# A change to a kernel

A Trainium2 kernel in raw Bass. Each change is traced through the code before it is run; then its result is given, and at the end why.

## The inputs

The reference program's inputs, by name, type and shape:

~~~text
L0_attn_x: float32 [4, 2048, 512]
L0_attn_W_kv_down: float32 [512, 128]
L0_attn_W_k_up: float32 [128, 512]
L0_attn_W_v_up: float32 [128, 512]
L0_attn_W_q: float32 [512, 512]
L0_attn_W_q_rope: float32 [512, 32]
L0_attn_W_k_rope: float32 [128, 32]
L0_attn_W_o: float32 [512, 512]
L0_ffn_W_r: float32 [512, 512]
L0_ffn_W_k: float32 [512, 512]
L0_ffn_W_v: float32 [512, 512]
L0_ffn_mu_r: float32 [512]
L0_ffn_mu_k: float32 [512]
L0_c: float32 [4, 512]
L0_wmod: float32 [512, 3072]
~~~

## The kernel

This version passes the check below. Parts that the changes do not touch are left out, as marked.

~~~python
from contextlib import ExitStack
import concourse.bass as bass
from concourse import mybir
F32 = mybir.dt.float32
F32R = mybir.dt.float32r
BF16 = mybir.dt.bfloat16
ALU = mybir.AluOpType
ACT = mybir.ActivationFunctionType
AX_X = mybir.AxisListType.X
P = 128
NB, T, D = 4, 2048, 512
NH, HD, DR = 16, 32, 32
DC = 128
CH = 512
NCH = NB * T // CH
TCH = T // CH
NC = D // P
TB = CH // P
GH = P // HD
NG = NH // GH
NU = NG * NB
SCALE = (HD + DR) ** -0.5
# ... lines 23 to 26 left out
def waits(eng, *pairs):
    pairs = [(sem, v if isinstance(v, int) else eng.snap(v)) for sem, v in pairs]
    for sem, v in pairs:
        eng.wait_ge(sem, v)
def wait_alone(eng, sem, value, mark):
    eng.wait_ge(sem, value)
    eng.sem_inc(mark, 1)
def three_pass(mm, out, stat, mov, first=True, last=True):
    mm(out, stat[0], mov[0], start=first, stop=False)
    mm(out, stat[1], mov[0], start=False, stop=False)
    return mm(out, stat[0], mov[1], start=False, stop=last)
def setup(nc, keep, dram, scratch):
    with ExitStack() as ctx:
        sb = lambda n, s, d: ctx.enter_context(nc.sbuf_tensor("mod_" + n, s, d))
        sem = lambda n: ctx.enter_context(nc.semaphore("mod_" + n))
# ... lines 42 to 46 left out
        ps_col = ctx.enter_context(nc.psum_tensor("mod_ps_col", [P, 6 * NC, NB], F32))
        ps_row = ctx.enter_context(nc.psum_tensor("mod_ps_row", [NB, 2, D], F32))
# ... lines 49 to 52 left out
        block = ctx.enter_context(nc.Block())
# ... lines 54 to 62 left out
        def _(act):
            act.wait_ge(c_in, 16 * NC)
            nc.scalar.activation(e_t[:], c_t[:], ACT.Exp, scale=-1.0).then_inc(e_done, 1)
        @block.gpsimd
        def _(pool):
            pool.memset(keep["ident_f"][:], 0.0).then_inc(fill, 1)
            pool.memset(keep["ident_b"][:], 0.0).then_inc(fill, 1)
            pool.memset(keep["mask_kq"][:], 0.0).then_inc(fill, 1)
            pool.memset(keep["mask_qk"][:], 0.0).then_inc(fill, 1)
            pool.wait_ge(fill, 4)
            for name in ("ident_f", "ident_b"):
                pool.affine_select(out=keep[name][:], in_=keep[name][:], compare_op=ALU.not_equal, fill=1.0,
                                   base=0, pattern=[[-1, P]], channel_multiplier=1).then_inc(filled, 1)
            pool.affine_select(out=keep["mask_kq"][:], in_=keep["mask_kq"][:], compare_op=ALU.is_ge, fill=MASKED,
                               base=0, pattern=[[1, P]], channel_multiplier=-1).then_inc(filled, 1)
            pool.affine_select(out=keep["mask_qk"][:], in_=keep["mask_qk"][:], compare_op=ALU.is_ge, fill=MASKED,
                               base=0, pattern=[[-1, P]], channel_multiplier=1).then_inc(filled, 1)
        @block.vector
        def _(dve):
# ... lines 82 to 86 left out
            dve.memset(keep["minus_half"][:], -0.5)
            dve.memset(keep["ones32"][:], 1.0)
            link(dve.memset(keep["carry_flag"][:], 1.0))
            for n in range(0, NCH, TCH):
                dve.memset(keep["carry_flag"][:, n:n + 1], 0.0)
            dve.wait_ge(e_done, 1)
            link(dve.tensor_scalar(e_t[:], e_t[:], 1.0, None, ALU.add))
            link(dve.reciprocal(e_t[:], e_t[:]))
            dve.tensor_tensor(s_t[:], c_t[:], e_t[:], ALU.mult).then_inc(s_ready, 1)
            dve.wait_ge(col_ready, 1)
            for part, (idx, plus) in enumerate(((0, 0.0), (1, 1.0), (3, 0.0), (4, 1.0))):
                for b in range(NB):
                    dve.tensor_scalar(keep["mod"][:, part, :, b * TCH:(b + 1) * TCH],
                                      ps_col[:, idx * NC:(idx + 1) * NC, b:b + 1].broadcast_to([P, NC, TCH]),
                                      plus, None, ALU.add)
            dve.wait_ge(row_ready, 1)
            link(dve.tensor_copy(graw[:], ps_row[:]))
            link(dve.scalar_tensor_tensor(out=gabs[:], in0=graw[:], scalar=-1.0, in1=graw[:], op0=ALU.mult, op1=ALU.max))
            link(dve.tensor_scalar(graw[:], graw[:], 0.0, 2.0, ALU.is_ge, ALU.mult))
            link(dve.tensor_scalar(graw[:], graw[:], -1.0, None, ALU.add))
            dve.scalar_tensor_tensor(out=gate[:], in0=gabs[:], scalar=0.25, in1=graw[:],
                                     op0=ALU.max, op1=ALU.mult).then_inc(gate_ready, 1)
        @block.tensor
        def _(pe):
            pe.wait_ge(w_in, 16)
            pe.wait_ge(s_ready, 1)
            for i in range(6 * NC):
                for c in range(NC):
                    mm = pe.matmul(ps_col[:, i, :], wmod[:, c, i * P:(i + 1) * P], s_t[:, c, :],
                                   start=(c == 0), stop=(c == NC - 1))
            mm.then_inc(col_ready, 1)
            for j, part in enumerate((2, 5)):
                for c in range(NC):
                    mm = pe.matmul(ps_row[:, j, :], s_t[:, c, :], wmod[:, c, part * D:(part + 1) * D],
                                   start=(c == 0), stop=(c == NC - 1))
            mm.then_inc(row_ready, 1)
def projection(nc, keep, dram, scratch):
    with ExitStack() as ctx:
        sb = lambda n, s, d: ctx.enter_context(nc.sbuf_tensor("prj_" + n, s, d))
        sem = lambda n: ctx.enter_context(nc.semaphore("prj_" + n))
# ... lines 127 to 149 left out
        ps_t = ctx.enter_context(nc.psum_tensor("prj_ps_t", [P, NC, CH], F32))
        ps = ctx.enter_context(nc.psum_tensor("prj_ps_proj", [P, 4, CH], F32))
# ... lines 152 to 162 left out
        IDX = {g: i for i, g in enumerate(GRP)}
        USES = [len(range(s, NGRP, 4)) for s in range(4)]
        HI = {g: i + 1 for i, g in enumerate(["c", "q0", "q1", "q2", "q3", "k0", "k1", "k2", "k3"])}
# ... lines 166 to 174 left out
        sp_mark, dve_mark, pool_mark = sem("sp_mark"), sem("dve_mark"), sem("pool_mark")
        block = ctx.enter_context(nc.Block())
        @block.sync
        def _(sp):
# ... lines 179 to 198 left out
            def body(n, load_x, load_tab):
                if load_x:
                    wait_alone(sp, xn_ready, TB * (n + 1) + TB, sp_mark)
                    sp.dma_start(x_sb[:], x_v[n + 2]).then_inc(x_in, 16)
                wait_alone(sp, hi_ready, len(HI) * n + HI["q3"], sp_mark)
                sp.dma_start(to["q_hi"][n], as_f32(q[0][:])).then_inc(st_q, 16)
                wait_alone(sp, *was_taken("q3", n), sp_mark)
                wait_alone(sp, *was_taken("q2", n), sp_mark)
                wait_alone(sp, *was_taken("q1", n), sp_mark)
                wait_alone(sp, *was_taken("q0", n), sp_mark)
                sp.dma_start(to["q_lo"][n], as_f32(q[1][:])).then_inc(st_q, 16)
                wait_alone(sp, rot_hi, 2 * n + 2, sp_mark)
# ... lines 211 to 214 left out
                wait_alone(sp, rot_lo, 2 * n + 2, sp_mark)
                for j in range(2):
                    sp.dma_start(to_r[1][j][n], as_f32(rot[1][:, j, None, :]).broadcast_to([DR, NG, CH])).then_inc(st_r, 16)
                wait_alone(sp, hi_ready, len(HI) * n + HI["k3"], sp_mark)
                sp.dma_start(to["k_hi"][n], as_f32(k[0][:])).then_inc(st_k, 16)
                for g in ("k3", "k2", "k1", "k0"):
                    wait_alone(sp, *was_taken(g, n), sp_mark)
                sp.dma_start(to["k_lo"][n], as_f32(k[1][:])).then_inc(st_k, 16)
                for g in ("v0", "v1", "v2", "v3"):
                    wait_alone(sp, *was_taken(g, n), sp_mark)
# ... lines 225 to 232 left out
        def _(dve):
            for t in taken:
                dve.sem_inc(t, 1)
            dve.wait_ge(w_in, 16 * 10)
            for i, (raw, (hi, lo)) in enumerate(weights):
                dve.wait_ge(w_hi, i + 1)
                dve.tensor_tensor(lo[:], raw[:], as_f32(hi[:]), ALU.subtract).then_inc(w_lo, 1)
            def layernorm(n):
# ... lines 241 to 247 left out
                dve.tensor_scalar(veps[:], mv[:, :, 1], EPS, None, ALU.add).then_inc(veps_done, 1)
            def normalise(n, reuse):
                dve.wait_ge(rstd_done, n + 1)
                if reuse:
                    dve.wait_ge(t_ready, NC * n)
                for m in range(TB):
                    dve.tensor_scalar(xn[:, m, :], x_sb[:, m, :], mv[:, m, 0:1], rstd[:, m:m + 1],
                                      ALU.subtract, ALU.mult).then_inc(xn_ready, 1)
            def modulate(n, reuse):
                for c in range(NC):
# ... lines 258 to 260 left out
                    dve.tensor_scalar(h_f[:, c, :], ps_t[:, c, :], keep["mod"][:, 1, c, bass.ds(n, 1)],
                                      keep["mod"][:, 0, c, bass.ds(n, 1)], ALU.mult, ALU.add).then_inc(hf_ready, 1)
            def rotate(g, j, n, reuse):
# ... lines 264 to 267 left out
                dve.tensor_tensor(rot_a[:, j, :], ps[0:DR, b, :], rot_tab[0:DR, :], ALU.mult).then_inc(rot_mul, 1)
                dve.tensor_tensor(rot_b[:, j, :], ps[DR:2 * DR, b, :], rot_tab[DR:2 * DR, :], ALU.mult).then_inc(taken[b], 1)
# ... lines 270 to 273 left out
                dve.tensor_tensor(rot_f[:, j, :], rot_a[:, j, :], rot_b[:, j, :], ALU.add).then_inc(rot_sum, 1)
# ... lines 275 to 280 left out
            def body(n, nxt, reuse):
                rotate("qr", 0, n, reuse)
                low_part("c", ckv[1][:], ckv[0][:], n, None, 0)
                if nxt:
                    layernorm(n + 1)
                low_part("q0", q[1][:, 0, :], q[0][:, 0, :], n, st_q, 32)
                if nxt:
                    normalise(n + 1, True)
                for g in range(1, 3):
                    low_part(f"q{g}", q[1][:, g, :], q[0][:, g, :], n, st_q, 32)
                if nxt:
# ... lines 292 to 297 left out
            normalise(0, False)
# ... lines 299 to 304 left out
        def _(act):
            for s in (st_q, st_k, st_v, st_r):
                act.sem_inc(s, 1)
# ... lines 308 to 325 left out
            def body(n, nxt):
# ... lines 327 to 330 left out
                if nxt:
# ... lines 332 to 345 left out
        def _(pool):
            def inv_std(n):
                pool.wait_ge(veps_done, n + 1)
                pool.tensor_tensor(rstd[:], veps[:], keep["minus_half"][:], ALU.pow).then_inc(rstd_done, 1)
# ... lines 350 to 356 left out
            def body(n, nxt):
                low_rotary(0, n)
                if nxt:
# ... lines 360 to 368 left out
        def _(pe):
            mm = pe.matmul
            def transposes(n, reuse):
# ... lines 372 to 374 left out
                for c in range(NC):
                    for m in range(TB):
                        last = pe.transpose(ps_t[:, c, m * P:(m + 1) * P], xn[:, m, c * P:(c + 1) * P], keep["ident_f"][:])
                    last.then_inc(t_ready, 1)
            def over_channels(g, w, lo_col, width, n):
                pe.wait_ge(*bank_free(g, n))
                for c in range(NC):
                    last = three_pass(mm, ps[0:width, IDX[g] % 4, :],
                                      [a[:, c, lo_col:lo_col + width] for a in w], [a[:, c, :] for a in h],
                                      first=(c == 0), last=(c == NC - 1))
                last.then_inc(grp_ready, 1)
            def from_latent(g, stat, mov, width, n):
                pe.wait_ge(*bank_free(g, n))
                three_pass(mm, ps[0:width, IDX[g] % 4, :], stat, mov).then_inc(grp_ready, 1)
            def body(n, nxt):
# ... lines 390 to 394 left out
                if nxt:
                    transposes(n + 1, True)
                over_channels("q3", w_q, 3 * P, P, n)
                pe.wait_ge(*was_taken("c", n))
                from_latent("kr", [a[:] for a in w_kr], [a[:] for a in ckv], 2 * DR, n)
                for g in range(NG):
                    from_latent(f"k{g}", [a[:, 0, g * P:(g + 1) * P] for a in w_up], [a[:] for a in ckv], P, n)
                for m in range(TB):
                    from_latent(f"v{m}", [a[:, m * P:(m + 1) * P] for a in ckv], [a[:, 1, :] for a in w_up], P, n)
            pe.wait_ge(w_lo, len(weights))
            transposes(0, False)
            with pe.Fori(0, NCH - 1) as n:
                body(n, True)
            body(NCH - 1, False)
STEPS = [TB * (j + 1) for j in range(TCH)]
# ... lines 410 to 442 stand in the diff
        sb = lambda n, s, d: ctx.enter_context(nc.sbuf_tensor("att_" + n, s, d))
        sem = lambda n: ctx.enter_context(nc.semaphore("att_" + n))
        k_a = sb("k_a", [P, GH, T], F32R)
        k_b = sb("k_b", [2 * HD + 1, GH, T], F32R)
        q_a = [sb(f"q_a{j}", [P, GH, CH], F32R) for j in range(TCH)]
# ... lines 448 to 460 stand in the diff
        v_in = [sem(f"v_in{j}") for j in range(TCH)]
        m_in = [sem(f"m_in{j}") for j in range(TCH)]
        scores_ready = sem("scores_ready")
        probs_ready = sem("probs_ready")
        pv_done = sem("pv_done")
# ... lines 466 to 471 stand in the diff
        max_ready = sem("max_ready")
        ones_ready = sem("ones_ready")
        PLAN = max_schedule()
# ... lines 475 to 504 stand in the diff
            return NPIECE * (u - 1 if j < 2 else u) + NAHEAD + ORDER.index((j, "turn")) + 1
        sp_mark, dve_mark, pool_mark = sem("sp_mark"), sem("dve_mark"), sem("pool_mark")
        block = ctx.enter_context(nc.Block())
        @block.sync
        def _(sp):
            heads = {a: scratch[a].rearrange("n (h r) t -> n r h t", h=GH) for a in ("q_hi", "q_lo", "k_hi", "k_lo")}
            def rotary(a, i):
                return scratch[a][i][:, None, :].broadcast_to([DR, GH, CH])
            def load_q(u, j):
                i = TCH * u + j
                for row, src in ((0, heads["q_hi"][i]), (HD, rotary("qr_hi", i)),
                                 (2 * HD, heads["q_hi"][i]), (3 * HD, rotary("qr_hi", i))):
                    sp.dma_start(as_f32(q_a[j][row:row + HD, :, :]), src).then_inc(q_in[j], 16)
                for row, src in ((0, heads["q_lo"][i]), (HD, rotary("qr_lo", i))):
                    sp.dma_start(as_f32(q_b[j][row:row + HD, :, :]), src).then_inc(q_in[j], 16)
            def load_k(u, j):
                i = TCH * u + j
                for row, src in ((0, heads["k_hi"][i]), (HD, rotary("kr_hi", i)),
                                 (2 * HD, heads["k_lo"][i]), (3 * HD, rotary("kr_lo", i))):
                    sp.dma_start(as_f32(k_a[row:row + HD, :, j * CH:(j + 1) * CH]), src).then_inc(k_in[j], 16)
                for row, src in ((0, heads["k_hi"][i]), (HD, rotary("kr_hi", i))):
                    sp.dma_start(as_f32(k_b[row:row + HD, :, j * CH:(j + 1) * CH]), src).then_inc(k_in[j], 16)
            def load_v(u, j):
                sp.dma_start(v[:, j, :, :], scratch["v"][TCH * u + j]).then_inc(v_in[j], 16)
            def place_max(u, j):
                wait_alone(sp, piece_taken, turned(u, j), sp_mark)
                sp.dma_start(as_f32(q_b[j][2 * HD:2 * HD + 1, :, :]).rearrange("o h (r t) -> o (h r) t", t=P),
                             as_f32(neg_max[:, j, :])).then_inc(m_in[j], 16)
            def store_o(u, j):
                wait_alone(sp, o_ready, TCH * u + j + 2, sp_mark)
                sp.dma_start(scratch["o"][TCH * u + j], o_sb[:]).then_inc(o_stored, 16)
            def body(u, nxt):
                for j in range(TCH - 1):
# ... lines 538 to 549 stand in the diff
                        if j == 1:
                            place_max(u + 1, 0)
                    load_q(u + 1, TCH - 1)
                store_o(u, TCH - 1)
                if nxt:
                    place_max(u + 1, 1)
            for j in range(TCH):
                load_k(0, j)
                load_q(0, j)
                load_v(0, j)
            place_max(0, 0)
            place_max(0, 1)
            with sp.Fori(0, NU - 1) as u:
                body(u, True)
            body(NU - 1, False)
# ... lines 565 to 582 stand in the diff
                act.wait_ge(o_ready, TCH * u + j + 1)
                act.copy(o_raw[:], ps_o[:]).then_inc(o_copied, 1)
            def body(u):
                for j in range(TCH):
                    for i in range(STEPS[j]):
                        exponentials(u, j, i)
                        if i == 0 and j:
                            take_output(u, j - 1)
                take_output(u, TCH - 1)
            with act.Fori(0, NU) as u:
                body(u)
        @block.vector
# ... lines 595 to 601 stand in the diff
                    j, seq, bank = item[0], NPIECE * u + place + n, (place + n) % MBANKS
                    dve.wait_ge(piece_ready, seq + 1)
                    if item[1] == "turn":
# ... lines 605 to 615 stand in the diff
                                      ALU.max).then_inc(piece_taken, 1)
# ... lines 617 to 643 stand in the diff
                        place += len(part)
                        if n < len(extra):
                            extra[n]()
            maxima(0, AHEAD, 0)
            with dve.Fori(0, NU - 1) as u:
                body(u, True)
# ... lines 650 to 670 stand in the diff
        def _(pe):
            mm = pe.matmul
            pe.sem_inc(pv_done, RING)
            pe.wait_ge(ones_ready, 1)
            def loads(u):
                return 6 * 16 * (u + 1)
# ... lines 677 to 693 stand in the diff
                    if kc == 0:
                        pe.wait_ge(q_in[j], loads(u))
                    pe.wait_ge(k_in[kc], loads(u))
                width = CH if kc < j else (r + 1) * P
                last = mm(ps_m[:, bank, 0:width], q_a[j][:, hh, r * P:(r + 1) * P], k_a[:, hh, kc * CH:kc * CH + width],
                          start=True, stop=(kc < j))
                if kc == j:
# ... lines 701 to 740 stand in the diff
                    parts = [lambda hh=hh: scores(u, j, i, hh) for hh in range(GH) if s < NSTEP]
                    if before:
                        parts.append(lambda: weighted_values(u, *before))
                    items = kept_items(s, nxt)
# ... lines 745 to 752 stand in the diff
            with pe.Fori(0, NU - 1) as u:
                body(u, True)
            body(NU - 1, False)
def feedforward(nc, keep, dram, scratch, out):
    with ExitStack() as ctx:
        sb = lambda n, s, d: ctx.enter_context(nc.sbuf_tensor("ffn_" + n, s, d))
        sem = lambda n: ctx.enter_context(nc.semaphore("ffn_" + n))
        pair = lambda n, s: (sb(n + "_hi", s, F32R), sb(n + "_lo", s, F32R))
        w_o, w_r, w_k, w_v = (pair(n, [P, NC, D]) for n in ("w_o", "w_r", "w_k", "w_v"))
        mu = sb("mu", [P, 2, NC], F32)
        gate = sb("gate", [P, NB, 2, D], F32)
        att_f = sb("att_f", [P, NG, CH], F32)
        att = pair("att", [P, NG, CH])
        x_sb = sb("x_sb", [P, TB, D], F32)
        x1 = sb("x1", [P, TB, D], F32)
# ... lines 768 to 779 left out
        ps_t = ctx.enter_context(nc.psum_tensor("ffn_ps_t2", [P, NC, CH], F32))
        ps = ctx.enter_context(nc.psum_tensor("ffn_ps_ffn", [P, 4, CH], F32))
# ... lines 782 to 797 left out
        IDX = {g: i for i, g in enumerate(GRP)}
        def skipped(g, n):
            return 1 if isinstance(n, int) and n == NCH - 1 and g[0] in "kv" else 0
# ... lines 801 to 806 left out
        def o_ready(m, n):
            return (grp_ready, m + 1) if isinstance(n, int) and n == 0 else ready(f"o{m}", n - 1)
        def o_taken(m, n):
            return (taken[m], 1) if isinstance(n, int) and n == 0 else was_taken(f"o{m}", n - 1)
        sp_mark, dve_mark, pool_mark = sem("sp_mark"), sem("dve_mark"), sem("pool_mark")
        block = ctx.enter_context(nc.Block())
        @block.sync
        def _(sp):
# ... lines 815 to 821 left out
            for i, name in enumerate(("w_o", "w_r", "w_k", "w_v")):
# ... lines 823 to 833 left out
            def body(n, ahead):
                if ahead:
                    wait_alone(sp, att_lo, NG * (n + 2), sp_mark)
                    sp.dma_start(att_f[:], att_v[n + 2]).then_inc(att_in, 16)
                    wait_alone(sp, x1_ready, TB * (n + 2), sp_mark)
                    sp.dma_start(x_sb[:], x_v[n + 2]).then_inc(x_in, 16)
                wait_alone(sp, y_ready, TB * n + TB + 1, sp_mark)
# ... lines 841 to 847 left out
        def _(dve):
            dve.sem_inc(x1_copied, 1)
            dve.sem_inc(y_ready, 1)
# ... lines 851 to 853 left out
            for i, w in enumerate((w_r, w_k, w_v)):
# ... lines 855 to 858 left out
            def attention_out(n):
                b = n // TCH
                dve.wait_ge(x1_copied, TB * n + 1)
                for m in range(TB):
                    dve.wait_ge(*o_ready(m, n))
                    dve.tensor_tensor(x1[:, m, :], ps[:, m, :], gate[:, bass.ds(b, 1), 0, :].rearrange("p o d -> p (o d)"),
                                      ALU.mult).then_inc(taken[m], 1)
            def layernorm(n):
# ... lines 867 to 873 left out
                dve.tensor_scalar(veps[:], mv[:, :, 1], EPS, None, ALU.add).then_inc(veps_done, 1)
            def normalise(n):
                dve.wait_ge(rstd_done, n + 1)
                for m in range(TB):
                    dve.tensor_scalar(xn[:, m, :], x1[:, m, :], mv[:, m, 0:1], rstd[:, m:m + 1],
                                      ALU.subtract, ALU.mult).then_inc(xn_ready, 1)
            def modulate(n, reuse):
# ... lines 881 to 883 left out
                dve.tensor_scalar(h2[:, :, 0:1], h2[:, :, CH:CH + 1], keep["carry_flag"][:, bass.ds(n, 1)], None,
                                  ALU.mult).then_inc(carry_ready, 1)
                dve.wait_ge(carry_ready, n + 2)
                for c in range(NC):
                    dve.wait_ge(t_ready, NC * n + c + 1)
                    dve.tensor_scalar(h2[:, c, 1:1 + CH], ps_t[:, c, :], keep["mod"][:, 3, c, bass.ds(n, 1)],
                                      keep["mod"][:, 2, c, bass.ds(n, 1)], ALU.mult, ALU.add).then_inc(h2_ready, 1)
            def mix(n, c):
# ... lines 892 to 894 left out
                for j in range(2):
                    dve.scalar_tensor_tensor(out=mix_f[:, c % 2, j, :], in0=diff[:, c, :], scalar=mu[:, j, c:c + 1],
                                             in1=h2[:, c, 0:CH], op0=ALU.mult, op1=ALU.add).then_inc(mix_ready, 1)
            def mix_low(n, c):
                for j, dst in enumerate((mix_r, mix_k)):
# ... lines 900 to 907 left out
            def value_out(n, m):
                dve.wait_ge(*ready(f"v{m}", n))
                dve.wait_ge(gate_ready, TB * n + m + 1)
                dve.tensor_tensor(gate_r[:, m, :], ps[:, m, :], gate_r[:, m, :], ALU.mult).then_inc(taken[m], 1)
            def body(n, nxt):
                if nxt:
# ... lines 914 to 917 left out
                if nxt:
                    normalise(n + 1)
                    modulate(n + 1, True)
                for c in range(NC):
                    value_out(n, c)
                    if nxt:
# ... lines 924 to 926 left out
                if nxt:
# ... lines 928 to 930 left out
            normalise(0)
# ... lines 932 to 939 left out
        def _(act):
            act.sem_inc(y_stored, 1)
            act.wait_ge(w_in, 16)
            act.copy(w_o[0][:], att_f[:]).then_inc(w_hi, 1)
            for i, w in enumerate((w_r, w_k, w_v)):
# ... lines 945 to 950 left out
            def mix_high(n):
                for c in range(NC):
                    for j, dst in enumerate((mix_r, mix_k)):
# ... lines 954 to 963 left out
            def body(n, nxt):
                if nxt:
# ... lines 966 to 980 left out
                if nxt:
# ... lines 982 to 988 left out
        def _(pool):
# ... lines 990 to 993 left out
            def residual(n):
                for m in range(TB):
                    pool.wait_ge(x_in, 16 * n + 16)
                    pool.wait_ge(*o_taken(m, n))
                    pool.tensor_tensor(x1[:, m, :], x1[:, m, :], x_sb[:, m, :], ALU.add).then_inc(x1_ready, 1)
            def inv_std(n):
                pool.wait_ge(veps_done, n + 1)
                pool.tensor_tensor(rstd[:], veps[:], keep["minus_half"][:], ALU.pow).then_inc(rstd_done, 1)
# ... lines 1002 to 1006 left out
            def body(n, nxt):
                b = n // TCH
                if nxt:
                    low_attention(n + 1)
                for m in range(TB):
                    wait_alone(pool, *was_taken(f"r{m}", n), pool_mark)
                    pool.tensor_tensor(gate_r[:, m, :], gate_r[:, m, :],
                                       gate[:, bass.ds(b, 1), 1, :].rearrange("p o d -> p (o d)"), ALU.mult).then_inc(gate_ready, 1)
                if nxt:
# ... lines 1016 to 1020 left out
                if nxt:
                    shift(n + 1)
                for m in range(TB):
                    pool.wait_ge(*was_taken(f"v{m}", n))
                    pool.wait_ge(x1_copied, TB * n + m + 2)
                    pool.tensor_tensor(x1_kept[:, m, :], x1_kept[:, m, :], gate_r[:, m, :], ALU.add).then_inc(y_ready, 1)
# ... lines 1027 to 1035 left out
        def _(pe):
            mm = pe.matmul
            def token_rows(g, act_pair, w, m, n):
                pe.wait_ge(*bank_free(g, n))
                for c in range(NC):
                    last = three_pass(mm, ps[:, m, :], [a[:, c, m * P:(m + 1) * P] for a in act_pair],
                                      [a[:, c, :] for a in w], first=(c == 0), last=(c == NC - 1))
                last.then_inc(grp_ready, 1)
            def attention_out(n, reuse):
                pe.wait_ge(att_lo, NG * n + NG)
                for m in range(TB):
                    if reuse:
                        pe.wait_ge(*bank_free(f"o{m}", n - 1))
                    for c in range(NG):
                        last = three_pass(mm, ps[:, m, :], [a[:, c, m * P:(m + 1) * P] for a in att],
                                          [a[:, c, :] for a in w_o], first=(c == 0), last=(c == NG - 1))
                    last.then_inc(grp_ready, 1)
            def transposes(n, reuse):
# ... lines 1054 to 1056 left out
                for c in range(NC):
                    for m in range(TB):
                        last = pe.transpose(ps_t[:, c, m * P:(m + 1) * P], xn[:, m, c * P:(c + 1) * P], keep["ident_f"][:])
                    last.then_inc(t_ready, 1)
            def keys(m, n):
                pe.wait_ge(*bank_free(f"k{m}", n))
                for c in range(NC):
                    last = three_pass(mm, ps[:, m, :], [a[:, c, m * P:(m + 1) * P] for a in w_k],
                                      [a[:, c, :] for a in mix_k], first=(c == 0), last=(c == NC - 1))
                last.then_inc(grp_ready, 1)
            def body(n, nxt):
# ... lines 1068 to 1070 left out
                if nxt:
# ... lines 1072 to 1074 left out
                if nxt:
# ... lines 1076 to 1079 left out
            for i in range(3):
                pe.wait_ge(w_in, 16 * (i + 2))
                pe.wait_ge(w_lo, i + 1)
                for c in range(NC):
                    for m in range(NC):
                        last = pe.transpose(ps_t[:, c, m * P:(m + 1) * P], att_f[:, m, c * P:(c + 1) * P], keep["ident_f"][:])
                    last.then_inc(w_turned, 1)
# ... lines 1087 to 1092 left out
def rope_table():
    import numpy as np
    inv_freq = (np.float32(1.0) / np.float32(10000.0) ** (np.arange(0, DR, 2, dtype=np.float32) / np.float32(DR))).astype(np.float32)
    angle = np.outer(np.arange(T, dtype=np.float32), inv_freq).astype(np.float32).T
# ... lines 1097 to 1100 left out
def adaln_block(nc, dram, out):
# ... lines 1102 to 1109 left out
    with ExitStack() as ctx:
        sb = lambda n, s, d: ctx.enter_context(nc.sbuf_tensor(n, s, d))
        keep = {
            "ident_f": sb("ident_f", [P, P], F32), "ident_b": sb("ident_b", [P, P], BF16),
            "mask_kq": sb("mask_kq", [P, P], BF16), "mask_qk": sb("mask_qk", [P, P], BF16),
            "ones32": sb("ones32", [P, HD], F32), "minus_half": sb("minus_half", [P, TB], F32),
# ... lines 1116 to 1118 left out
        setup(nc, keep, dram, scratch)
        projection(nc, keep, dram, scratch)
        attention(nc, keep, scratch)
        feedforward(nc, keep, dram, scratch, out)
# ... lines 1123 to 1128 left out
def kernel(**inputs):
# ... lines 1130 to 1135 left out
    for short, name in _INS.items():
# ... lines 1137 to 1142 left out
    out = nc.dram_tensor("out_dram", (NB, T, D), _mybir.dt.float32, kind="ExternalOutput").ap()
# ... lines 1144 to 1146 left out
~~~

## The check

Each version is built for the chip and then run in the instruction-level simulator with its race detector on. The run must end, and the outputs must be finite and agree with the reference within bounds. A version can fail by a data race, a semaphore race, a deadlock, NaN or inf, wrong values, a read of memory that it has not written, or a refusal by the build. The simulator fills memory that was never written with NaN and refuses most reads of bytes that still belong to an earlier tile.

## Change 1, to the kernel above

~~~diff
--- before.py
+++ after.py
@@ -410,33 +410,31 @@
 FIRST = [sum(STEPS[:j]) for j in range(TCH)]
 NSTEP = sum(STEPS)
 RING = 4
+SBANKS = 3
 MBANKS = 3
-DVE_SHARES = ([(0, 1), 2, 3], [], [(3, 4), 7, 10], [(2, 3), 5, 6, 8, 11])
-def sum_shares():
-    dve, pool = [], []
-    for j in range(TCH):
-        mine = [x if isinstance(x, tuple) else (x,) for x in DVE_SHARES[j]]
-        left = [i for i in range(STEPS[j]) if all(i not in x for x in mine)]
-        dve += [(j, x) for x in mine]
-        pool += [(j, x) for x in ([tuple(left[:2])] + [(i,) for i in left[2:]] if left else [])]
-    return dve, pool
+SHARE_OF = ("TTTT", "GGGGTGGG", "GGGTGGGTGGGG", "GGVVGVGTGGTGGGGG")
+def step_width(s):
+    j = max(j for j in range(TCH) if FIRST[j] <= s)
+    return CH - max(0, s - FIRST[j] - TB * j) * P
+def sum_shares(who):
+    out = []
+    for j, owners in enumerate(SHARE_OF):
+        mine = [i for i, o in enumerate(owners) if o == who]
+        if mine:
+            out += [(j, (mine[0], mine[1]))] + [(j, (i,)) for i in mine[2:]]
+    return out
 def max_pieces(j):
-    return [(j, hh, r, kc) for hh in range(GH) for r in range(TB) for kc in range(j + 1)]
-def spread(items, steps):
-    out, done = {}, 0
-    for i, s in enumerate(steps):
-        upto = len(items) * (i + 1) // len(steps)
-        out[s] = items[done:upto]
-        done = upto
-    return out
+    return [(j, hh, r, kc) for kc in range(j + 1) for hh in range(GH) for r in range(TB)]
 def max_schedule():
     plan = {s: [] for s in range(NSTEP + 1)}
-    for j, steps, turn in ((2, range(0, 9), 10), (3, range(9, 21), 22), (0, range(31, 34), 35), (1, range(34, NSTEP), NSTEP)):
-        for s, items in spread(max_pieces(j), steps).items():
-            plan[s] += items
+    for j, steps, turn in ((2, range(0, 10), 11), (3, range(10, 22), 23), (0, range(30, 33), 34), (1, range(33, NSTEP), NSTEP)):
+        items, seen, done = max_pieces(j), 0, 0
+        for s in steps:
+            seen += step_width(s)
+            upto = len(items) * seen // sum(map(step_width, steps))
+            plan[s] += items[done:upto]
+            done = upto
         plan[turn].append((j, "turn"))
-    for j in range(TCH):
-        plan[min(FIRST[j] + STEPS[j] + 1, NSTEP)].append((j, "den"))
     return plan
 def attention(nc, keep, scratch):
     with ExitStack() as ctx:
@@ -448,13 +446,14 @@
         q_b = [sb(f"q_b{j}", [2 * HD + 1, GH, CH], F32R) for j in range(TCH)]
         v = sb("v", [P, TCH, TB, P], F32)
         probs = [sb(f"probs{i}", [P, GH, CH], F32) for i in range(RING)]
-        sums = {"dve": sb("sum_dve", [P, GH, CH], F32), "pool": sb("sum_pool", [P, GH, CH], F32)}
+        sum_v, sum_g = (sb(n, [P, GH, CH], F32) for n in ("sum_v", "sum_g"))
         piece_max = sb("piece_max", [P, TCH, GH * TB, TCH], F32)
         row_max = sb("row_max", [P, TCH, GH * TB], F32)
         neg_max = sb("neg_max", [GH * TB, TCH, P], F32R)
         o_raw, rden, o_sb = (sb(n, [P, CH], F32) for n in ("o_raw", "rden", "o_sb"))
-        ps_s = [ctx.enter_context(nc.psum_tensor(f"att_ps_s{i}", [P, 2, CH], F32)) for i in range(2)]
+        ps_s = [ctx.enter_context(nc.psum_tensor(f"att_ps_s{i}", [P, CH], F32)) for i in range(SBANKS)]
         ps_o = ctx.enter_context(nc.psum_tensor("att_ps_o", [P, CH], F32))
+        ps_d = ctx.enter_context(nc.psum_tensor("att_ps_d", [P, CH], F32))
         ps_m = ctx.enter_context(nc.psum_tensor("att_ps_m", [P, MBANKS, CH], F32))
         q_in = [sem(f"q_in{j}") for j in range(TCH)]
         k_in = [sem(f"k_in{j}") for j in range(TCH)]
@@ -466,6 +465,8 @@
         sum_dve = sem("sum_dve")
         sum_pool = sem("sum_pool")
         o_copied = sem("o_copied")
+        den_ready = sem("den_ready")
+        rden_ready = sem("rden_ready")
         o_ready = sem("o_ready")
         o_stored = sem("o_stored")
         piece_ready, piece_taken = sem("piece_ready"), sem("piece_taken")
@@ -475,30 +476,26 @@
         ORDER = [item for s in range(NSTEP + 1) for item in PLAN[s]]
         AHEAD = max_pieces(0) + [(0, "turn")] + max_pieces(1) + [(1, "turn")]
         NPIECE = len(ORDER)
-        assert NPIECE % MBANKS == 0 and NSTEP % RING == 0
+        assert NSTEP % RING == 0
         NAHEAD = len(AHEAD)
-        SHARES = dict(zip(("dve", "pool"), sum_shares()))
-        COUNT = {"dve": lambda j, x: 4 if (j, x) == (0, (0, 1)) else 2, "pool": lambda j, x: 1}
-        done, per_unit = {}, {}
-        for eng in ("dve", "pool"):
-            total = 0
-            for j, x in SHARES[eng]:
-                total += COUNT[eng](j, x)
-                for i in x:
-                    done[j, i] = (eng, total)
-            per_unit[eng] = total
-        sum_sem = {"dve": sum_dve, "pool": sum_pool}
+        SHARES = {who: sum_shares(who) for who in "VG"}
+        SUM_SEM, SUM_PER = {"V": sum_dve, "G": sum_pool}, {"V": 2, "G": 1}
+        PER_UNIT = {who: SUM_PER[who] * len(SHARES[who]) for who in "VG"}
+        def heads_ready(u, s, hh):
+            return GH * (NSTEP * u + s) + hh + 1 + SBANKS
         def summed(u, j, i):
-            eng, total = done[j, i]
-            return sum_sem[eng], per_unit[eng] * (u + 1) + total
-        def all_summed(u, j):
-            return [(sum_sem[e], per_unit[e] * (u + 1) + max(done[j, i][1] for i in range(STEPS[j]) if done[j, i][0] == e))
-                    for e in owners(j)]
-        def owners(j):
-            return sorted({done[j, i][0] for i in range(STEPS[j])})
+            who = SHARE_OF[j][i]
+            at = next(n for n, (jj, steps) in enumerate(SHARES[who]) if jj == j and i in steps)
+            return SUM_SEM[who], PER_UNIT[who] * (u + 1) + SUM_PER[who] * (at + 1)
+        CLOSED = [j for j in range(TCH) if set(SHARE_OF[j]) != {"T"}]
+        def denominators_ready(u, j):
+            if j not in CLOSED:
+                return pv_done, NSTEP * u + FIRST[j] + STEPS[j] + RING
+            return den_ready, len(CLOSED) * u + CLOSED.index(j) + 2
+        DEN_AT = {min(FIRST[j] + STEPS[j] + 1, NSTEP): j for j in range(TCH)}
         STEP_OF = [(j, i) for j in range(TCH) for i in range(STEPS[j])]
         def kept_items(s, nxt):
-            return [it for it in PLAN[s] if nxt or it[0] >= 2 or it[1] == "den"]
+            return [it for it in PLAN[s] if nxt or it[0] >= 2]
         def turned(u, j):
             if isinstance(u, int) and u == 0 and j < 2:
                 return AHEAD.index((j, "turn")) + 1
@@ -538,12 +535,12 @@
                     if j >= 1:
                         place_max(u, j + 1)
                     if nxt:
-                        wait_alone(sp, scores_ready, 2 * NSTEP * u + 2 * (FIRST[j] + STEPS[j]), sp_mark)
+                        wait_alone(sp, scores_ready, GH * (NSTEP * u + FIRST[j] + STEPS[j]), sp_mark)
                         load_q(u + 1, j)
                     store_o(u, j)
                 if nxt:
                     for j in range(TCH):
-                        wait_alone(sp, scores_ready, 2 * NSTEP * u + 2 * (FIRST[TCH - 1] + TB * (j + 1)), sp_mark)
+                        wait_alone(sp, scores_ready, GH * (NSTEP * u + FIRST[TCH - 1] + TB * (j + 1)), sp_mark)
                         load_k(u + 1, j)
                         wait_alone(sp, pv_done, NSTEP * u + FIRST[TCH - 1] + TB * (j + 1) + RING, sp_mark)
                         load_v(u + 1, j)
@@ -565,18 +562,20 @@
             sp.wait_ge(o_stored, 16 * NU * TCH + 1)
         @block.scalar
         def _(act):
-            act.sem_inc(probs_ready, 1)
+            act.sem_inc(probs_ready, SBANKS)
             act.sem_inc(o_copied, 1)
             def exponentials(u, j, i):
                 s = FIRST[j] + i
                 c0 = max(0, i - TB * j) * P
-                pv_old = NSTEP * u + s + 1
-                sem_old, sum_old = summed(u if s >= RING else u - 1, *STEP_OF[(s - RING) % NSTEP])
-                for hp in range(2):
-                    act.wait_ge(scores_ready, 2 * NSTEP * u + 2 * s + hp + 1)
-                    if hp == 0:
-                        waits(act, (pv_done, pv_old), (sem_old, sum_old))
-                    act.activation(probs[s % RING][:, 2 * hp:2 * hp + 2, c0:CH], ps_s[hp][:, :, c0:CH], ACT.Exp,
+                old = (s - RING) % NSTEP
+                for hh in range(GH):
+                    act.wait_ge(scores_ready, GH * (NSTEP * u + s) + hh + 1)
+                    if hh == 0:
+                        need = [(pv_done, NSTEP * u + s + 1)]
+                        if SHARE_OF[STEP_OF[old][0]][STEP_OF[old][1]] != "T":
+                            need.append(summed(u if s >= RING else u - 1, *STEP_OF[old]))
+                        waits(act, *need)
+                    act.activation(probs[s % RING][:, hh, c0:CH], ps_s[(GH * s + hh) % SBANKS][:, c0:CH], ACT.Exp,
                                    scale=SCALE).then_inc(probs_ready, 1)
             def take_output(u, j):
                 act.wait_ge(pv_done, NSTEP * u + FIRST[j] + STEPS[j] + RING)
@@ -595,7 +594,8 @@
         def _(dve):
             dve.sem_inc(o_ready, 1)
             dve.sem_inc(o_stored, 1)
-            dve.sem_inc(sum_dve, per_unit["dve"])
+            dve.sem_inc(sum_dve, PER_UNIT["V"])
+            dve.sem_inc(rden_ready, 1)
             dve.memset(as_f32(k_b[2 * HD:2 * HD + 1, :, :]), 1.0).then_inc(ones_ready, 1)
             def maxima(u, items, place):
                 for n, item in enumerate(items):
@@ -605,11 +605,6 @@
                         dve.tensor_scalar(neg_max[:, j, :], ps_m[0:GH * TB, bank, 0:P], -1.0, None,
                                           ALU.mult).then_inc(piece_taken, 1)
                         continue
-                    if item[1] == "den":
-                        dve.reciprocal(rden[:], ps_m[:, bank, :]).then_inc(piece_taken, 1)
-                        waits(dve, (piece_taken, seq + 1), (o_copied, TCH * u + j + 2), (o_stored, 16 * (TCH * u + j) + 1))
-                        dve.tensor_tensor(o_sb[:], o_raw[:], rden[:], ALU.mult).then_inc(o_ready, 1)
-                        continue
                     _, hh, r, kc = item
                     width = CH if kc < j else (r + 1) * P
                     dve.tensor_reduce(piece_max[:, j, hh * TB + r, kc:kc + 1], ps_m[:, bank, 0:width], AX_X,
@@ -617,27 +612,32 @@
                     if item == max_pieces(j)[-1]:
                         dve.wait_ge(piece_taken, seq + 1)
                         dve.tensor_reduce(row_max[:, j, :], piece_max[:, j, :, 0:j + 1], AX_X, ALU.max).then_inc(max_ready, 1)
-            def sum_halves(u, j, steps):
-                def half(hp):
-                    acc = sums["dve"][:, 2 * hp:2 * hp + 2, :]
-                    s = FIRST[j] + steps[-1]
-                    c0 = max(0, steps[-1] - TB * j) * P
-                    new = probs[s % RING][:, 2 * hp:2 * hp + 2, :]
-                    dve.wait_ge(probs_ready, 2 * NSTEP * u + 2 * s + hp + 2)
-                    if len(steps) == 2:
-                        first = probs[(FIRST[j] + steps[0]) % RING][:, 2 * hp:2 * hp + 2, :]
-                        dve.tensor_tensor(acc[:, :, c0:CH], first[:, :, c0:CH], new[:, :, c0:CH], ALU.add).then_inc(sum_dve, 1)
-                        if c0:
-                            dve.tensor_copy(acc[:, :, 0:c0], first[:, :, 0:c0]).then_inc(sum_dve, 1)
-                    else:
-                        dve.wait_ge(sum_dve, summed(u, j, steps[0])[1] - 2)
-                        dve.tensor_tensor(acc[:, :, c0:CH], acc[:, :, c0:CH], new[:, :, c0:CH], ALU.add).then_inc(sum_dve, 1)
-                return [lambda hp=hp: half(hp) for hp in range(2)]
+            def normalise(u, j):
+                dve.wait_ge(*denominators_ready(u, j))
+                dve.reciprocal(rden[:], ps_d[:]).then_inc(rden_ready, 1)
+                waits(dve, (rden_ready, TCH * u + j + 2), (o_copied, TCH * u + j + 2), (o_stored, 16 * (TCH * u + j) + 1))
+                dve.tensor_tensor(o_sb[:], o_raw[:], rden[:], ALU.mult).then_inc(o_ready, 1)
+            def add_up(u, j, steps, hp):
+                acc = sum_v[:, 2 * hp:2 * hp + 2, :]
+                s = FIRST[j] + steps[-1]
+                c0 = CH - step_width(s)
+                new = probs[s % RING][:, 2 * hp:2 * hp + 2, c0:CH]
+                dve.wait_ge(probs_ready, heads_ready(u, s, 2 * hp + 1))
+                if len(steps) == 2:
+                    first = probs[(FIRST[j] + steps[0]) % RING][:, 2 * hp:2 * hp + 2, :]
+                    dve.tensor_tensor(acc, first, new, ALU.add).then_inc(sum_dve, 1)
+                else:
+                    dve.wait_ge(sum_dve, summed(u, j, steps[0])[1] - 2)
+                    dve.tensor_tensor(acc[:, :, c0:CH], acc[:, :, c0:CH], new, ALU.add).then_inc(sum_dve, 1)
             def body(u, nxt):
                 place = NAHEAD
-                halves = {FIRST[j] + x[-1] + 1: sum_halves(u, j, x) for j, x in SHARES["dve"]}
+                shares = {FIRST[j] + x[-1] + 1: (j, x) for j, x in SHARES["V"]}
                 for s in range(NSTEP + 1):
-                    items, extra = kept_items(s, nxt), halves.get(s, [])
+                    items, extra = kept_items(s, nxt), []
+                    if s in shares:
+                        extra = [lambda hp=hp: add_up(u, *shares[s], hp) for hp in range(2)]
+                    if s in DEN_AT:
+                        extra.append(lambda: normalise(u, DEN_AT[s]))
                     for n in range(len(extra) + 1):
                         part = items[len(items) * n // (len(extra) + 1):len(items) * (n + 1) // (len(extra) + 1)]
                         maxima(u, part, place)
@@ -650,21 +650,20 @@
             body(NU - 1, False)
         @block.gpsimd
         def _(pool):
-            pool.sem_inc(sum_pool, per_unit["pool"])
-            acc = sums["pool"]
+            pool.sem_inc(sum_pool, PER_UNIT["G"])
+            pool.sem_inc(den_ready, 1)
             def body(u):
-                for j, steps in SHARES["pool"]:
+                for j, steps in SHARES["G"]:
                     s = FIRST[j] + steps[-1]
-                    c0 = max(0, steps[-1] - TB * j) * P
-                    new = probs[s % RING]
-                    pool.wait_ge(probs_ready, 2 * NSTEP * u + 2 * s + 3)
+                    c0 = CH - step_width(s)
+                    new = probs[s % RING][:, :, c0:CH]
+                    pool.wait_ge(probs_ready, heads_ready(u, s, GH - 1))
                     if len(steps) == 2:
-                        before = ORDER.index((j - 1, "den")) + 1 if j > 1 else 0
-                        pool.wait_ge(piece_ready, NPIECE * u + NAHEAD + before)
-                        pool.tensor_tensor(acc[:], probs[(FIRST[j] + steps[0]) % RING][:], new[:], ALU.add).then_inc(sum_pool, 1)
+                        pool.wait_ge(den_ready, len(CLOSED) * u + CLOSED.index(j) + 1)
+                        pool.tensor_tensor(sum_g[:], probs[(FIRST[j] + steps[0]) % RING][:], new, ALU.add).then_inc(sum_pool, 1)
                     else:
                         pool.wait_ge(sum_pool, summed(u, j, steps[0])[1] - 1)
-                        pool.tensor_tensor(acc[:, :, c0:CH], acc[:, :, c0:CH], new[:, :, c0:CH], ALU.add).then_inc(sum_pool, 1)
+                        pool.tensor_tensor(sum_g[:, :, c0:CH], sum_g[:, :, c0:CH], new, ALU.add).then_inc(sum_pool, 1)
             with pool.Fori(0, NU) as u:
                 body(u)
         @block.tensor
@@ -677,17 +676,11 @@
             def maximum(unit, item, place, u):
                 j, seq, bank = item[0], NPIECE * unit + place, place % MBANKS
                 if place >= MBANKS:
-                    pe.wait_ge(piece_taken, seq - MBANKS + 1)
+                    used = max(p for p in range(NAHEAD, NAHEAD + NPIECE) if p % MBANKS == bank) - NPIECE
+                    pe.wait_ge(piece_taken, NPIECE * unit + (max(place - MBANKS, used) if place < NAHEAD + MBANKS else place - MBANKS) + 1)
                 if item[1] == "turn":
                     pe.wait_ge(max_ready, TCH * u + j + 1)
                     pe.transpose(ps_m[0:GH * TB, bank, 0:P], row_max[:, j, :], keep["ident_f"][:]).then_inc(piece_ready, 1)
-                    return
-                if item[1] == "den":
-                    waits(pe, *all_summed(unit, j))
-                    for e in owners(j):
-                        last = over_keys(ps_m[:, bank, :], lambda hh: keep["ones32"][:], sums[e],
-                                         start=(e == owners(j)[0]), stop=(e == owners(j)[-1]))
-                    last.then_inc(piece_ready, 1)
                     return
                 _, hh, r, kc = item
                 if hh == 0 and r == 0:
@@ -701,40 +694,57 @@
                     last = mm(ps_m[:, bank, width - P:width], keep["ident_b"][:], keep["mask_qk"][:], start=False, stop=True)
                 last.then_inc(piece_ready, 1)
             def scores(u, j, i, hh):
-                s, hp = FIRST[j] + i, hh // 2
+                s = FIRST[j] + i
+                at, bank = GH * s + hh, (GH * s + hh) % SBANKS
                 c0 = max(0, i - TB * j) * P
-                if hh % 2 == 0:
-                    need = [(probs_ready, 2 * NSTEP * u + max(2 * s + hp - 2, -1) + 2)]
-                    if i == 0 and hh == 0:
-                        need.append((m_in[j], 16 * u + 16))
-                    if i == TB * j and hh == 0:
-                        need.append((k_in[j], loads(u)))
-                    waits(pe, *need)
-                out = ps_s[hp][:, hh % 2, c0:CH]
+                used = at - SBANKS if at >= SBANKS else max(k for k in range(GH * NSTEP) if k % SBANKS == bank) - GH * NSTEP
+                need = [(probs_ready, GH * NSTEP * u + used + 1 + SBANKS)]
+                if i == 0 and hh == 0:
+                    need.append((m_in[j], 16 * u + 16))
+                if i == TB * j and hh == 0:
+                    need.append((k_in[j], loads(u)))
+                waits(pe, *need)
+                out = ps_s[bank]
                 diagonal = i >= TB * j
-                mm(out, k_a[:, hh, i * P:(i + 1) * P], q_a[j][:, hh, c0:CH], start=True, stop=False)
-                last = mm(out, k_b[:, hh, i * P:(i + 1) * P], q_b[j][:, hh, c0:CH], start=False, stop=not diagonal)
+                mm(out[:, c0:CH], k_a[:, hh, i * P:(i + 1) * P], q_a[j][:, hh, c0:CH], start=True, stop=False)
+                last = mm(out[:, c0:CH], k_b[:, hh, i * P:(i + 1) * P], q_b[j][:, hh, c0:CH], start=False, stop=not diagonal)
                 if diagonal:
-                    last = mm(ps_s[hp][:, hh % 2, c0:c0 + P], keep["ident_b"][:], keep["mask_kq"][:], start=False, stop=True)
-                if hh % 2:
-                    last.then_inc(scores_ready, 1)
+                    last = mm(out[:, c0:c0 + P], keep["ident_b"][:], keep["mask_kq"][:], start=False, stop=True)
+                last.then_inc(scores_ready, 1)
             def over_keys(out, stat, mov, start, stop, c0=0):
                 for hh in range(GH):
                     last = mm(out[hh * HD:(hh + 1) * HD, c0:CH], stat(hh), mov[:, hh, c0:CH],
                               start=start, stop=stop, skip_group_check=True)
                 return last
+            ones = lambda hh: keep["ones32"][:]
             def weighted_values(u, j, i):
                 s = FIRST[j] + i
-                pe.wait_ge(probs_ready, 2 * NSTEP * u + 2 * s + 3)
+                c0 = max(0, i - TB * j) * P
+                pe.wait_ge(probs_ready, heads_ready(u, s, GH - 1))
                 if i == 0:
                     pe.wait_ge(o_copied, TCH * u + j + 1)
                 if i == TB * j:
                     pe.wait_ge(v_in[j], 16 * u + 16)
-                over_keys(ps_o, lambda hh: v[:, i // TB, i % TB, hh * HD:(hh + 1) * HD], probs[s % RING], start=(i == 0),
-                          stop=(i == STEPS[j] - 1), c0=max(0, i - TB * j) * P).then_inc(pv_done, 1)
+                last = over_keys(ps_o, lambda hh: v[:, i // TB, i % TB, hh * HD:(hh + 1) * HD], probs[s % RING],
+                                 start=(i == 0), stop=(i == STEPS[j] - 1), c0=c0)
+                if SHARE_OF[j][i] == "T":
+                    first = i == SHARE_OF[j].index("T")
+                    if first:
+                        pe.wait_ge(rden_ready, TCH * u + j + 1)
+                    last = over_keys(ps_d, ones, probs[s % RING], start=first,
+                                     stop=(j not in CLOSED and i == STEPS[j] - 1), c0=c0)
+                last.then_inc(pv_done, 1)
+            def close_denominators(u, j):
+                if "T" not in SHARE_OF[j]:
+                    pe.wait_ge(rden_ready, TCH * u + j + 1)
+                owners = [o for o in "VG" if o in SHARE_OF[j]]
+                waits(pe, *[summed(u, j, SHARE_OF[j].rindex(o)) for o in owners])
+                for o in owners:
+                    last = over_keys(ps_d, ones, {"V": sum_v, "G": sum_g}[o],
+                                     start=("T" not in SHARE_OF[j] and o == owners[0]), stop=(o == owners[-1]))
+                last.then_inc(den_ready, 1)
             def body(u, nxt):
                 place = NAHEAD
-                unit_of = lambda it: u if it[0] >= 2 or it[1] == "den" else u + 1
                 before = None
                 for s in range(NSTEP + 1):
                     j, i = STEP_OF[s] if s < NSTEP else (TCH, 0)
@@ -745,8 +755,10 @@
                     for n, part in enumerate(parts):
                         part()
                         for it in items[len(items) * n // len(parts):len(items) * (n + 1) // len(parts)]:
-                            maximum(u, it, place, unit_of(it))
+                            maximum(u, it, place, u if it[0] >= 2 else u + 1)
                             place += 1
+                    if DEN_AT.get(s) in CLOSED:
+                        close_denominators(u, DEN_AT[s])
                     before = (j, i)
             for place, item in enumerate(AHEAD):
                 maximum(0, item, place, 0)
~~~

### Trace

1. Hunks in order.
 - Schedule: `SHARE_OF` and `step_width` replace `DVE_SHARES`; `max_pieces` now runs kc outermost; `max_schedule` gets new ranges and loses the "den" items.
 - Buffers: `sum_v`, `sum_g`; `ps_s` becomes 3 tensors of one bank; `ps_d` is new; `den_ready` and `rden_ready` are new.
 - Counts: the assert loses `NPIECE % MBANKS == 0`; `heads_ready`, `summed`, `denominators_ready`, `DEN_AT` are new.
 - SP: the `scores_ready` thresholds use GH per step.
 - ACT: one activation per head; the sum wait is dropped for "T" steps.
 - DVE: `normalise` and `add_up`, with initial increments of `sum_dve` and `rden_ready`.
 - Pool: the first add of a share list waits on `den_ready`.
 - PE: `maximum` has a new `piece_taken` threshold; `scores` uses `bank = at % 3`; `weighted_values` also feeds `ps_d`; `close_denominators` is new.

2. Constants. TCH=4, TB=4, GH=4; STEPS = 4, 8, 12, 16; FIRST = 0, 4, 12, 24; NSTEP=40. The PSUM banks are 3 (`ps_s`) + 1 (`ps_o`) + 1 (`ps_d`) + 3 (`ps_m`) = 8, which fits. The share strings have lengths 4, 8, 12, 16. G has 6+9+10 = 25 shares, V has 2, so `PER_UNIT` is G 25, V 4.

3. Score banks. A unit has 160 heads, and 160 % 3 = 1, so the rotation restarts unevenly. Does the wait follow? At `at`=0, bank 0 was last used by head 159, so `used` = -1 and the threshold is 160u+3. ACT starts at 3 and adds one per head, so 160u+3 means that head 159 of the last unit is done. At `at`=1, head 157 gives `used` = -3 and 160u+1; `at`=2 gives 160u+2. For u=0 these are 3, 1, 2, all met by `act.sem_inc(probs_ready, SBANKS)`. From `at`=3 the distance is three heads. No reuse gap remains.

4. Probs ring. ACT at s waits for `pv_done` at 40u+s+1; PE starts it at 4, so that is the weighted-values step s-4. "T" steps put `then_inc(pv_done, 1)` on the last `ps_d` matmul, so the dropped sum wait loses nothing. For s=0..3 the old steps are (3,12) to (3,15), all G. At u=0 `summed(-1, ...)` asks for 22 to 25, and Pool starts at 25.

5. `ps_d`. The first "T" steps are i = 0, 4, 3, 7 for j = 0..3, each with c0=0, so `start` covers every column. Before it comes `rden_ready` at 4u+j+1, the previous reciprocal. Closing matmuls use start=False over full sums. The first Pool add waits `den_ready` at 3u+1, 3u+2, 3u+3, the preceding close each time. The PE write and the DVE read of this bank are thus ordered.

6. Could `normalise` lock PE and DVE at s=13? The weighted spread of 64 items over steps 10 to 21 has total width 5376; the cumulative counts are 3, 4, 10, 16, so step 13 has 6 items. DVE takes 3, then normalises, then takes 3. PE issues all six before the close, and the sixth needs only the third taken. That is just enough, so there is no cycle here. Step 25 has no items, and step 40 has only the turn.

7. Maximum banks. `NPIECE` = 16+32+48+64 plus 4 turns = 164, and 164 % 3 = 2; `NAHEAD` = 16+1+32+1 = 50. The new code computes
 `used = max(p for p in range(NAHEAD, NAHEAD + NPIECE) if p % MBANKS == bank) - NPIECE`.
 The range is 50..213. Bank 0 gives 213, bank 1 gives 211, bank 2 gives 212, so `used` is 49, 47, 48. For places 50, 51, 52 of a later unit (banks 2, 0, 1) these name the last users in the previous unit, which is what the bank shift needs.

8. Is the same expression sound in the prologue? `for place, item in enumerate(AHEAD): maximum(0, item, place, 0)` passes places 0..49 with unit 0. The branch is `max(place - MBANKS, used) if place < NAHEAD + MBANKS`, and every prologue place is below 53.
 - Places 0, 1, 2: `place >= MBANKS` is false, so no wait; three pieces are issued.
 - Place 3: bank 0, `used`=49, max(0, 49)=49, so PE waits for `piece_taken` >= 50.
 - A middle place, 20, bank 2: max(17, 48)=48, a wait for 49.
 - The last, 49, bank 1: max(46, 47)=47, a wait for 48.

9. Who can raise `piece_taken` to 50 while PE stands at place 3? DVE increments it once per piece or turn, in `maxima`, after `dve.wait_ge(piece_ready, seq + 1)`. For its fourth item that wait is for 4. PE has raised `piece_ready` only three times, because place 3 sits behind its wait. `piece_taken` stays at 3. The printed initial increments cover `o_ready`, `o_stored`, `sum_dve`, `rden_ready`, `probs_ready`, `o_copied`, `sum_pool`, `den_ready` and `pv_done`; none raises `piece_taken`. The earlier code asked for `seq - MBANKS + 1` = 1 here, which DVE's first take met.

10. The rest of the core then stands still. SP waits in `place_max(0, 0)` for `piece_taken` >= 17. PE never leaves the prologue, so no score is formed; ACT waits on `scores_ready`, and Pool waits on `probs_ready`. Nothing outside the PE/DVE pair breaks the cycle.

11. Remaining places. The kc-outer order still meets `pe.wait_ge(k_in[kc], loads(u))` at hh=0, r=0 of every kc. In `add_up`, the first pair (2,3) is full width, and the later add waits for the earlier two halves. The Pool operands are all SBUF, as the Trainium skill's PSUM page demands, since GpSimd has no access to PSUM.

12. Weighing. Score banks, probs ring, denominators and closing order hold in the counts. The prologue wait is wrong on every schedule: PE needs 50 takes before issuing the fourth piece, and DVE can make only three. It is met at the start of attention, before any new `ps_d` or score access. The forecast is a deadlock.

Verdict before the run: it deadlocks (chance of passing: 3 in 100).

### Result

The version deadlocked.

~~~text
DeadlockException: Deadlock detected!
simulate(): machine quiescent with 52 timeline(s) still parked — deadlock:
  core 0 I-1419: parked on SemWait { wait: SyncWait { sync_type: semaphore, id: 169, ant_name: Some("att_piece_taken"), wait_mode: sem_ge_imm, wait_value: Some(17), wait_reg: None }, receive_overhead_ns: 0 }
  core 0 I-1677: parked on SemWait { wait: SyncWait { sync_type: semaphore, id: 158, ant_name: Some("att_scores_ready"), wait_mode: sem_ge_reg, wait_value: None, wait_reg: Some("Activation_tmp_1673") }, receive_overhead_ns: 4 }
  core 0 I-2644: parked on SemWait { wait: SyncWait { sync_type: semaphore, id: 168, ant_name: Some("att_piece_ready"), wait_mode: sem_ge_imm, wait_value: Some(4), wait_reg: None }, receive_overhead_ns: 7 }
[cut]
~~~

## Trying a fix

Steps 8 to 10 found it: the `piece_ready` wait for 4 is DVE's fourth item, the `piece_taken` wait for 17 is SP's `place_max(0, 0)`. The message is cut before any PE line. `used` needs a lower bound, `NAHEAD`; no other printed threshold applies it.

~~~diff
--- before.py
+++ after.py
@@ -678,5 +678,5 @@
                 if place >= MBANKS:
                     used = max(p for p in range(NAHEAD, NAHEAD + NPIECE) if p % MBANKS == bank) - NPIECE
-                    pe.wait_ge(piece_taken, NPIECE * unit + (max(place - MBANKS, used) if place < NAHEAD + MBANKS else place - MBANKS) + 1)
+                    pe.wait_ge(piece_taken, NPIECE * unit + (max(place - MBANKS, used) if NAHEAD <= place < NAHEAD + MBANKS else place - MBANKS) + 1)
                 if item[1] == "turn":
                     pe.wait_ge(max_ready, TCH * u + j + 1)
~~~

Place 3 now waits for one take and place 49 for 47, each of a piece already issued. Places 50, 51 and 52 keep thresholds 49, 50 and 50 in unit 0, all reachable; later units keep the corrected bank distance. No count or buffer changes. The risk is a fault hidden behind the prologue, in the `ps_d` handover or the DVE order around `normalise`; the printed counts for both close, so passing is likely. Chance of passing: 88 in 100.

The patched version passed the check.

The passing run confirms that bounding the branch by `NAHEAD` lets the prologue and every unit finish, simulator only, since the patched version was not run on a chip. It cures the fault and gives up nothing of the change. The lower bound is on `place`, not on `used` as the text before the run puts it: the value of `used` is the same, and only the places that apply it are fewer. Places 50 and 51 of unit 0, and 52 of later units, still wait for one or two takes more than bank reuse needs, through the change's own `max`. No run tested the other hunks alone.

## Why change 1 failed

The deciding rule comes from the code: a wait may not ask for an increment that depends on the waiter's own later work. Before the change, `assert NPIECE % MBANKS == 0` kept the bank distance at three across units, so `seq - MBANKS + 1` served every place. The Trainium skill's page on debugging hangs lists an unsatisfiable set of waits as a cause, so a chip would hang too (not run).

The trace in hindsight. The forecast was right, by the real cause. Steps 8 and 9 decided it.

One slip is in step 1: "`heads_ready`, `summed`, `denominators_ready`, `DEN_AT` are new". `def summed(u, j, i):` already stood in the earlier version; only its body changed.

These counts recompute: 164 pieces, 50 ahead, `used` 49, 47, 48, six items at step 13, and 25 and 4 sum increments. In the failing run PE never leaves the prologue and no score is formed, so it settles nothing about steps 3 to 6. The patched version passed with one line of `maximum` changed, which supports those steps in the simulator.

To carry over. When a wait's threshold gains a correction meant for some places, such as the wrap between units, evaluate it at every place that the code applies it to, a prologue included. Compare each threshold with the count that can be reached without the waiter's own later work.
